# A change to a kernel

A Trainium2 kernel in raw Bass for eight cores. Each change is traced through the code before it is run; then its result is given, and at the end why.

## The inputs

From the reference program:

~~~python
kernel_name = 'mk_macaron_d1_jaxref_2048_49be58'
def setup_inputs(seed: int = 0):
    np.random.seed(seed)
    _w = jnp.asarray
    def _L0_attn_setup():
        import jax, jax.numpy as jnp
        import numpy as np
        HIDDEN = 2048
        KEY = 2048
        EPS = 1e-05
        key = jax.random.key(seed)
        k1, k2, k3 = jax.random.split(key, 3)
        B, S = (4, 2048)
        x = jax.random.normal(k1, (B, S, HIDDEN), dtype=jnp.float32)
        bq = 1.0 / np.sqrt(HIDDEN)
        qkv = jax.random.uniform(k2, (HIDDEN, KEY * 3), minval=-bq, maxval=bq, dtype=jnp.float32)
        bo = 1.0 / np.sqrt(KEY)
        o_proj = jax.random.uniform(k3, (KEY, HIDDEN), minval=-bo, maxval=bo, dtype=jnp.float32)
        gamma = jnp.ones((HIDDEN,), dtype=jnp.float32)
        beta = jnp.zeros((HIDDEN,), dtype=jnp.float32)
        return {'x': x, 'qkv': qkv, 'o_proj': o_proj, 'gamma': gamma, 'beta': beta}
    _L0_attn_in = _L0_attn_setup()
    def _L0_ffn_setup():
        import jax, jax.numpy as jnp
        import numpy as np
        B, S, D, K, R = (4, 2048, 2048, 8, 64)
        key = jax.random.key(seed)
        ks = jax.random.split(key, 7)
        x = jax.random.normal(ks[0], (B, S, D), dtype=jnp.float32)
        U = jax.random.normal(ks[1], (K, D, R), dtype=jnp.float32) * 0.02
        V = jax.random.normal(ks[2], (K, R, D), dtype=jnp.float32) * 0.02
        W1 = jax.random.normal(ks[3], (D, D), dtype=jnp.float32) * 0.02
        b1 = jnp.zeros((D,), dtype=jnp.float32)
        W2 = jax.random.normal(ks[4], (D, K), dtype=jnp.float32) * 0.02
        b2 = jnp.zeros((K,), dtype=jnp.float32)
        return {'x': x, 'U': U, 'V': V, 'W1': W1, 'b1': b1, 'W2': W2, 'b2': b2}
    _L0_ffn_in = _L0_ffn_setup()
    _d = {
        "L0_attn_x": _L0_attn_in["x"],
        "L0_attn_qkv": _L0_attn_in["qkv"],
        "L0_attn_o_proj": _L0_attn_in["o_proj"],
        "L0_attn_gamma": _L0_attn_in["gamma"],
        "L0_attn_beta": _L0_attn_in["beta"],
        "L0_ffn_U": _L0_ffn_in["U"],
        "L0_ffn_V": _L0_ffn_in["V"],
        "L0_ffn_W1": _L0_ffn_in["W1"],
        "L0_ffn_b1": _L0_ffn_in["b1"],
        "L0_ffn_W2": _L0_ffn_in["W2"],
        "L0_ffn_b2": _L0_ffn_in["b2"],
    }
    _x0 = _d["L0_attn_x"]
    _d["L0_attn_x"] = jax.random.normal(jax.random.fold_in(jax.random.key(seed), 1), (8, 2048, 2048), dtype=_x0.dtype)
    del _x0
    return _d
~~~

## The kernel

This version passes the check below. Parts that the changes do not touch are left out, as marked.

~~~python
import numpy as np
import concourse.bass as bass
import concourse.mybir as mybir
from collections import namedtuple
F32 = mybir.dt.float32
BF16 = mybir.dt.bfloat16
AF = mybir.ActivationFunctionType
ALU = mybir.AluOpType
AX = mybir.AxisListType
S = 2048
D = 2048
R = 64
# ... lines 13 to 26 stand in the diff
N_UNIT = 84
MACROS = []
# ... lines 29 to 38 left out
M_O = 34
M_END = len(MACROS)
# ... lines 41 to 68 stand in the diff
        self.pro = []
        for n in range(4):
            for kind, no, sub in (("lns", n, 0), ("lnr", n, 0), ("w", 2 * n, 2), ("lne", n, 0), ("lnr", n, 1),
                                  ("w", 2 * n + 1, 3), ("lne", n, 1)):
# ... lines 73 to 107 stand in the diff
        self.rt = self.h = self.ra = 0
        self.rt_no = {}
        for M in range(M_END + 1):
# ... lines 111 to 129 left out
    def unit(self, kind, no, sub):
        turn = 0
        if kind in ("w", "u"):
            turn = self.turns[sub]
            self.before[kind, no] = self.buf_user[sub]
            self.turns[sub] += 1
        elif kind == "lns":
            turn = tuple(self.turns[:2])
            self.before[kind, no] = tuple(self.buf_user[:2])
# ... lines 139 to 159 stand in the diff
    def place(self):
# ... lines 161 to 191 left out
def build():
    nc = bass.Bass("TRN2", target_bir_lowering=False, dynamic_dma_scratch_size=2048)
    x_h = nc.dram_tensor("x", [S, D], F32, kind="ExternalInput").ap()
    wl_h = nc.dram_tensor("wl", [N_UNIT, 128, 2048], F32, kind="ExternalInput").ap()
    ul_h = nc.dram_tensor("ul", [4, 128, 2048], F32, kind="ExternalInput").ap()
# ... lines 197 to 200 left out
    x1_h = nc.dram_tensor("x1_scratch", [S, D], F32).ap()
    x2_h = nc.dram_tensor("x2_scratch", [S, D], F32).ap()
    ent_h = nc.dram_tensor("w_entries", [N_ENTRY, 128, 4096], BF16).ap()
    uent_h = nc.dram_tensor("u_entries", [4, 128, 4096], BF16).ap()
    yc_h = nc.dram_tensor("y_sums", [8, NQ, 128, 8192], BF16).ap()
    qd_h = nc.dram_tensor("q_split", [8, 128, 8192], BF16).ap()
    kd_h = nc.dram_tensor("k_split", [4, 128, 16384], BF16).ap()
    vd_h = nc.dram_tensor("v_split", [4, 128, 16384], BF16).ap()
# ... lines 209 to 215 stand in the diff
    Bt = at("bt", NQ * 8192, BF16, base)
    ring = at("ring", RING * 4096, BF16, off["ring"])
# ... lines 218 to 222 left out
    vx = at("vx", 4096, F32, off["vx"])
    vz = at("vz", 8192, BF16, off["vx"])
# ... lines 225 to 231 stand in the diff
    w2s = at("w2s", 256, BF16, c0, 1024)
    vec = at("vec", 48, F32, c0, 1536)
# ... lines 234 to 252 left out
    lgb = at("lgb", 512, F32, c0, 3072)
    w2f = at("w2f", 128, F32, off["ev"])
# ... lines 255 to 261 stand in the diff
        if name not in sem:
            sem[name] = nc.alloc_semaphore(name)
        return sem[name]
    prod, p1c, c11d = sm("prod"), sm("p1_copied"), sm("c11_read")
    uev, vev, c22d, c12d, c21d = sm("u_made"), sm("v_made"), sm("c22_made"), sm("c12_made"), sm("c21_made")
    hhi, hlo, rt, radd = sm("c_hi"), sm("c_lo"), sm("router_done"), sm("res_added")
    ld_r = [sm("ld_ring%d" % i) for i in range(4)]
    ld_b = [sm("ld_b%d" % i) for i in range(NQ)]
    ld_x = [sm("ld_xb%d" % i) for i in range(4)]
# ... lines 271 to 277 stand in the diff
    bv2, bsd2, br2, brr = sm("ln_v2"), sm("ln_sd2"), sm("ln_r2"), sm("ln_rr")
    rcp, ltr, ltd, ald = sm("r_copied"), sm("r_tr"), sm("r_logits"), sm("r_step")
    ald_a, atr, zmu, zhi, zlo = sm("r_exp"), sm("alpha_tr"), sm("z_mul"), sm("z_hi"), sm("z_lo")
    rsc = sm("res_scaled")
    um, uad, aex = sm("u_mm"), sm("u_added"), sm("alpha_wide")
# ... lines 283 to 289 left out
    def osf(n):
        return ostf[:, n % 4 * 512:(n % 4 + 1) * 512]
    def halves(kind, n):
        if kind in ("q", "v"):
# ... lines 294 to 299 left out
    def token_tile(tile, s, w, sub=0):
# ... lines 301 to 304 left out
    def consts_block():
# ... lines 306 to 308 left out
        with nc.Block() as blk:
# ... lines 310 to 330 left out
            def _(e):
                e.wait_ge(cwh, 1)
# ... lines 333 to 340 stand in the diff
    fill = [0]
    def sp_ring(e, upto):
# ... lines 343 to 363 left out
    def sp_b(e, tile, q):
        sp_emitted(e, pl.tile_done[tile])
        e.dma_start(out=Bt[:, q * 8192:(q + 1) * 8192], in_=yc_h[tile, q]).then_inc(ld_b[q], 16)
# ... lines 367 to 374 left out
    def sp_load(e, u):
        if u.kind in ("w", "u"):
# ... lines 377 to 379 left out
        elif u.kind == "lns":
            ln, i = divmod(u.no, 8)
            src = (x_h, x1_h, x2_h)[ln]
            for b in range(2):
# ... lines 384 to 391 left out
                e.dma_start(out=xbuf[b][:], in_=src[r * 128:(r + 1) * 128, :]).then_inc(ld_x[b], 16)
    def x1_done(h, p):
        return max(pl.ost_free[pl.ost["u", h, j]][2] for j in range(32) if pl.ost["u", h, j] % 4 == p)
    def x2_done(t, p):
# ... lines 396 to 407 stand in the diff
            else:
                on_pool, k = j < 3, j
                q = (W_EMIT if u.kind == "w" else Y_EMIT)[j][0]
                if u.kind == "w" and 16 <= u.no < 20:
                    i = u.no - 16
                    dst = ent_h[28 + q][:, i * 1024:(i + 1) * 1024]
# ... lines 414 to 418 left out
                elif u.kind == "lne":
# ... lines 420 to 422 left out
                    dst = yc_h[t, q][:, o:o + 1024]
                else:
                    dst = yc_h[4 + u.no // 8, q][:, u.no % 8 * 1024:(u.no % 8 + 1) * 1024]
            if on_pool:
# ... lines 427 to 433 stand in the diff
            return
        n = pl.ost[M, w, s]
        hi_out, hi_tok = w in (C22, C21), w in (C22, C12)
        if mac.kind in ("q", "k"):
# ... lines 438 to 458 left out
        tt = token_tile(mac.tile, s, w)
# ... lines 460 to 475 left out
    def piece(h, hh, j):
        d, tt = divmod(j, 8)
        r = hh % 2 * 4 + tt % 4 + 8 * (tt // 4)
# ... lines 479 to 526 stand in the diff
        p = pl.pos[k]
        e.wait_ge(ld_r[p % RING], 16 * (p // RING + 1))
# ... lines 529 to 532 left out
        first = q in (0, 2, 4)
        for s in range(2):
# ... lines 535 to 537 left out
            elif q == 1:
# ... lines 539 to 544 stand in the diff
                e.wait_ge(c11d, 2 * M + s + 1)
# ... lines 546 to 561 left out
            else:
                for di in range(8):
                    for wl_, yl_ in ((0, 0), (0, 1), (1, 0)):
                        wo = wr + di * 512 + wl_ * 256 + s * 128
                        rhs = bass.AP(Bt, bo + di * 256 + yl_ * 128, [[NQ * 8192, 128], [2048, 4], [1, 128]])
                        mm = e.matmul(out=bank(b), lhsT=ring[:, wo:wo + 128], rhs=rhs,
# ... lines 568 to 576 stand in the diff
        if n:
            e.wait_ge(lne, 2 * n)
        if u.no in LN_AFTER_Z and n % 4 == 0:
            l_free(e, LN_AFTER_Z[u.no])
        for b in range(2):
            for hh in range(2):
                for i in range(2):
                    di = 8 * hh + 4 * u.sub + 2 * r + i
                    c = LB[b] * 512 + hh * 256 + i * 128
                    tr = e.transpose(out=ps[:, c:c + 128], in_=xbuf[b][:, di * 128:(di + 1) * 128],
                                     identity=ident[:])
        tr.then_inc(lnt, 1)
# ... lines 589 to 614 left out
    def pe_alpha(e, t, c):
        e.wait_ge(aex, 4 * t + c + 1)
        if c == 0:
# ... lines 618 to 623 left out
            if t:
                e.wait_ge(uad, 32 * t)
        else:
            e.wait_ge(zmu, 8 * t + 2 * c)
        for th in range(2):
            for tb in range(4):
                o = LB[th] * 512 + tb * 128
                a = c % 2 * 1024 + (th * 4 + tb) * 128
                tr = e.transpose(out=ps[:, o:o + 128], in_=xbuf[0][:, a:a + 128], identity=ident[:])
# ... lines 633 to 650 stand in the diff
    def pe_after(e, k):
        M, q = divmod(k, 7)
        if M and q == 0 and MACROS[M - 1].kind == "h":
            pe_router(e, M - 1, C21)
        if M < M_END and MACROS[M].kind == "h" and q in (2, 5, 6):
# ... lines 656 to 663 stand in the diff
        return vx_tile(w, s) if MACROS[M].kind == "vx" else ctl(pl.ct[M, w, s])
# ... lines 665 to 678 left out
        if mac.kind in ("vx", "o"):
# ... lines 680 to 685 left out
    def act_tick(e, k, s):
        M, q = divmod(k, 7)
# ... lines 688 to 693 left out
        elif q == 1:
            c_wait(e, M, C11, s, False)
# ... lines 696 to 699 left out
            else:
                e.activation(out=c_of(M, C11, s), in_=bank(X[s]), func=AF.Identity).then_inc(c11d, 1)
            act_hi(e, M, C11, s)
# ... lines 703 to 734 stand in the diff
    def ev_done(u):
# ... lines 736 to 772 left out
    def act_stats(e, u, b):
        e.wait_ge(bmv, 2 * u.no + b + 1)
        e.activation(out=sdt[b][:], in_=mvt[b][:, 1:2], func=AF.Sqrt, bias=epst[:], scale=1.0).then_inc(bsd, 1)
# ... lines 776 to 778 left out
    def act_norm(e, u, b):
        e.wait_ge(bnm, 2 * u.no + b + 1)
        e.activation(out=xbuf[b][:], in_=xbuf[b][:], func=AF.Identity, scale=(rrt if u.no // 8 == 1 else rst)[b][:],
                     bias=nmt[b][:]).then_inc(byn, 1)
    def act_bg(e, u, s):
        if u.kind in ("w", "lne"):
            act_emit(e, u, (0, 3)[s], (3, 7)[s])
        elif u.kind == "u":
# ... lines 787 to 800 stand in the diff
    def act_expand(e, t, c):
        if c == 0:
            e.wait_ge(ald, 4 * (t + 1))
            buffer_free(e, pl.before["al", t])
        elif c >= 2:
            e.wait_ge(atr, 8 * t + 2 * c - 2)
        e.activation(out=xbuf[0][:, c % 2 * 1024:(c % 2 + 1) * 1024].rearrange("p (t k r) -> p t k r", k=2, r=64),
                     in_=bass.AP(al, 2 * c, [[64, 128], [8, 8], [1, 2], [0, 64]]), func=AF.Identity).then_inc(aex, 1)
    def act_z(e, t, c):
        for th in range(2):
            n = 8 * t + 2 * c + th
            e.wait_ge(zmu, n + 1)
            o = (c * 2 + th) * 1024
            e.activation(out=vz[:, o:o + 512], in_=lgb[:], func=AF.Identity).then_inc(zhi, 1)
    def act_after(e, k):
# ... lines 816 to 825 stand in the diff
                act_bg(e, pl.ubg[U_AFTER[M], i], 1)
    def dve_lo(e, M, w, s):
        mac = MACROS[M]
        if mac.kind in ("vx", "o"):
            return
        n = pl.ost[M, w, s]
        e.wait_ge(hhi, pl.hn[M, w, s])
        if mac.kind == "h":
            e.scalar_tensor_tensor(out=osl(n)[:, 512:1024], in0=ctl(pl.ct[M, w, s]), scalar=0.0,
                                   in1=osl(n)[:, 0:512], op0=ALU.max, op1=ALU.subtract).then_inc(hlo, 1)
        else:
            hi, lo = halves(mac.kind, n)
            e.tensor_tensor(out=lo, in0=like(mac.kind, ctl(pl.ct[M, w, s])), in1=hi,
                            op=ALU.subtract).then_inc(hlo, 1)
# ... lines 840 to 843 left out
    def dve_tick(e, k, s):
        M, q = divmod(k, 7)
        mac = MACROS[M]
        p1s, us = p1t[:, s * 512:(s + 1) * 512], ut[:, s * 512:(s + 1) * 512]
        b_lo = b_hi = None
# ... lines 849 to 857 stand in the diff
        elif q == 4:
            c = c_of(M, C22, s)
            c_wait(e, M, C22, s, True)
            e.wait_ge(prod, 2 * k + s + 1)
# ... lines 862 to 894 stand in the diff
            e.tensor_tensor(out=lo, in0=src, in1=hi, op=ALU.subtract).then_inc(elv, 1)
    def dve_stats(e, u, b):
        e.wait_ge(ld_x[b], 16 * (u.turn[b] + 1))
        for q in range(4):
            e.bn_stats(out=stat[b][:, 6 * q:6 * (q + 1)], in_=xbuf[b][:, q * 512:(q + 1) * 512]).then_inc(bst, 1)
        e.wait_ge(bst, 4 * (2 * u.no + b + 1))
        e.bn_aggr(out=mvt[b][:], in_=stat[b][:]).then_inc(bmv, 1)
    def dve_scale(e, u, b):
        n = 2 * u.no + b + 1
        e.wait_ge(bsd, n)
        e.reciprocal(out=rst[b][:], in_=sdt[b][:]).then_inc(brs, 1)
        e.wait_ge(brs, n)
        if u.no // 8 != 1:
            e.tensor_scalar(out=nmt[b][:], in0=mvt[b][:, 0:1], scalar1=rst[b][:], scalar2=-1.0, op0=ALU.mult,
                            op1=ALU.mult).then_inc(bnm, 1)
            return
        t = u.no - 8 + 8 * b
        e.tensor_scalar(out=avec[:, t:t + 1], in0=rst[b][:], scalar1=1.0, scalar2=None, op0=ALU.add)
        e.tensor_scalar(out=nvec[:, t:t + 1], in0=mvt[b][:, 0:1], scalar1=rst[b][:], scalar2=-1.0, op0=ALU.mult,
                        op1=ALU.mult)
        e.tensor_scalar(out=v2t[b][:], in0=mvt[b][:, 1:2], scalar1=rst[b][:], scalar2=rst[b][:], op0=ALU.mult,
                        op1=ALU.mult).then_inc(bv2, 1)
    def dve_second(e, u, b):
# ... lines 918 to 921 left out
        e.tensor_scalar(out=rrt[b][:], in0=r2t[b][:], scalar1=rst[b][:], scalar2=None, op0=ALU.mult).then_inc(brr, 1)
        e.wait_ge(brr, n)
# ... lines 924 to 942 stand in the diff
    al3 = al[:].rearrange("p (t k) -> p t k", k=8)
# ... lines 944 to 954 left out
        src = bass.AP(ps, RB[th] * 512, [[4096, 128], [16, 4], [1, 8], [8, 2]])
# ... lines 956 to 972 left out
    def dve_z(e, t, c):
        for th in range(2):
            n = 8 * t + 2 * c + th
            v = vx[:, (c * 2 + th) * 512:(c * 2 + th + 1) * 512]
            e.wait_ge(atr, n + 1)
            if n % 8:
                e.wait_ge(zlo, n)
            if c == 0 and th == 0:
                e.wait_ge(c11d, 2 * (VX_MACRO[t] + 1))
                e.wait_ge(c21d, 2 * (VX_MACRO[t] + 1))
            e.tensor_tensor(out=lgb[:], in0=bank(LB[th]), in1=v, op=ALU.mult).then_inc(zmu, 1)
            e.wait_ge(zhi, n + 1)
            o = (c * 2 + th) * 1024
            e.tensor_tensor(out=vz[:, o + 512:o + 1024], in0=lgb[:], in1=vz[:, o:o + 512],
                            op=ALU.subtract).then_inc(zlo, 1)
    VX_MACRO = [M for M in range(M_END) if MACROS[M].kind == "vx"]
    def dve_u_stage(e, h):
        for j in range(32):
# ... lines 991 to 1001 stand in the diff
            t = FF_TILE.index(MACROS[M].tile)
# ... lines 1003 to 1007 left out
            elif q == 3:
                dve_logit_sum(e, t, 1)
# ... lines 1010 to 1022 stand in the diff
            e.tensor_tensor(out=lo, in0=src, in1=hi, op=ALU.subtract).then_inc(elp, 1)
    def pool_res(e, M, w):
        for s in range(2):
            n = pl.ost[M, w, s]
            c = ctl(pl.ct[M, w, s])
            e.wait_ge({C11: c11d, C22: c22d, C12: c12d, C21: c21d}[w], 2 * M + s + 1)
            e.wait_ge(ld_o[n % 4], ld_o_count(n))
            tt = token_tile(MACROS[M].tile, s, w)
            for ts in range(2):
                r = osf(n)[:, ts * 256:(ts + 1) * 256]
                e.tensor_scalar(out=r, in0=r, scalar1=avec[:, tt + ts:tt + ts + 1], scalar2=nvec[:, tt + ts:tt + ts + 1],
                                op0=ALU.mult, op1=ALU.add).then_inc(rsc, 1)
            e.wait_ge(rsc, 2 * pl.hn[M, w, s])
# ... lines 1036 to 1044 stand in the diff
            for i in range(8):
                pool_emit(e, pl.ubg[U_AFTER[M], i])
    def first_block():
        K0, K1 = 0, 7 * M_O
        pro = pl.pro
        with nc.Block() as blk:
            @blk.sync
            def _(e):
# ... lines 1053 to 1072 stand in the diff
                for k in range(K0, K1):
                    sp_tick(e, k)
                for s in range(2):
                    sp_tile(e, M_O - 1, C21, s)
# ... lines 1077 to 1083 stand in the diff
                    if u.kind == "lnr":
                        pe_round(e, u, 0)
                        pe_round(e, u, 1)
                for k in range(K0, K1):
                    pe_tick(e, k)
# ... lines 1089 to 1113 stand in the diff
                for u in pro:
                    if u.kind in ("w", "lne"):
# ... lines 1116 to 1249 left out
    def av_block():
# ... lines 1251 to 1258 left out
        with nc.Block() as blk:
            @blk.sync
            def _(e):
# ... lines 1262 to 1281 left out
                for n in range(16):
                    if n == 8:
# ... lines 1284 to 1290 stand in the diff
                    pr, dv = divmod(n, 8)
                    m, sub = divmod(dv, 2)
                    if pr == 0 and sub == 0:
                        e.wait_ge(ld_v[m], 16)
                    for i, (g, hh) in enumerate(((pr, 0), (pr, 1), (pr + 2, 0), (pr + 2, 1))):
# ... lines 1296 to 1309 left out
                        mm.then_inc(amm, 1)
            @blk.scalar
            def _(e):
                for n in range(16):
                    old = pl.av[n - 1] if n else None
                    for i in range(4):
                        e.wait_ge(amm, 4 * n + i + 1)
# ... lines 1317 to 1323 stand in the diff
            @blk.vector
# ... lines 1325 to 1334 left out
    def last_block():
# ... lines 1336 to 1338 left out
        with nc.Block() as blk:
# ... lines 1340 to 1360 left out
            def _(e):
# ... lines 1362 to 1369 stand in the diff
                for c in range(4):
# ... lines 1371 to 1374 left out
            def _(e):
# ... lines 1376 to 1383 stand in the diff
                dve_u_stage(e, h)
# ... lines 1385 to 1401 left out
    half = w.shape[1] // 2
# ... lines 1403 to 1435 left out
~~~

## The check

Each version is built for the chip and then run in the instruction-level simulator with its race detector on. The run must end, and the outputs must be finite and agree with the reference within bounds. A version can fail by a data race, a semaphore race, a deadlock, NaN or inf, wrong values, a read of memory that it has not written, or a refusal by the build. The simulator fills memory that was never written with NaN and refuses most reads of bytes that still belong to an earlier tile.

## Change 1, to the kernel above

~~~diff
--- before.py
+++ after.py
@@ -13,14 +13,15 @@
 K = 8
 EPS = 1e-5
 SCALE = float(np.float32(1.0) / np.sqrt(np.float32(D)))
-RING = 4
+RING = 3
+EST = 8
 NQ = 7
 W_EMIT = ((0, 0), (1, 1), (6, 3), (4, 3), (3, 2), (2, 0), (5, 1))
 W_SUMS = ((3, 3, 2, "add", 0), (2, 0, 2, "sub", 0), (0, 3, 0, "sub", 1), (1, 1, 0, "sub", 3))
 Y_EMIT = ((0, 0), (1, 2), (5, 3), (4, 0), (3, 1), (2, 3), (6, 2))
 Y_SUMS = ((0, 1, 0, "sub", 0), (1, 3, 1, "sub", 0), (3, 3, 0, "sub", 1), (2, 2, 3, "sub", 3))
 Macro = namedtuple("Macro", "kind gemm tile m")
-Unit = namedtuple("Unit", "kind no sub e0 p0 v0 c0 turn")
+Unit = namedtuple("Unit", "kind no sub p0 v0 c0 turn")
 C11, C22, C12, C21 = range(4)
 ENTRY = {"W1": 0, "Q": 35, "K": 63, "V": 91, "O": 119}
 N_ENTRY = 147
@@ -41,28 +42,38 @@
 U_AFTER = {6: 0, 11: 1, 48: 2, M_END: 3}
 ALPHA_IN = {5: 0, 10: 1, 47: 2}
 FF_TILE = (0, 1, 6, 7)
-LN_START = ((0, 4), (44, 8), (84, 12), (268, 16), (298, 20))
-W_START = ((24, 35, 20), (40, 42, 31), (64, 70, 41), (75, 77, 47), (79, 83, 57), (104, 127, 61))
+LN_START = ((0, 4), (44, 8), (84, 12), (268, 16), (297, 20))
+W_START = ((24, 34, 20), (41, 42, 30), (64, 70, 39), (76, 77, 45), (79, 83, 54), (104, 130, 58))
 W_EARLY = {0: 10, 1: 11, 3: 12, 5: 13, 6: 14, 8: 15, 10: 16, 11: 17, 13: 18, 15: 19}
-U_WORK = {0: 33, 1: 49}
-def bg_kinds(k):
+U_WORK = {0: 31, 1: 46}
+def bg_kinds(h):
+    k, s = divmod(h, 2)
     work = []
     for k0, pair in LN_START:
-        if k0 <= k < k0 + 20:
-            n, st = divmod(k - k0, 5)
-            work.append((("lns", pair + n, 0), ("lnr", pair + n, 0), ("lne", pair + n, 0), ("lnr", pair + n, 1),
-                         ("lne", pair + n, 1))[st])
-    if k in W_EARLY:
-        work.append(("w", W_EARLY[k], 2 + W_EARLY[k] % 2))
-    if 20 <= k < 24:
-        work.append(("u", k - 20, k % 2))
-    for k0, k1, no in W_START:
-        if k0 <= k < k1:
-            work.append(("w", no + k - k0, (no + k - k0) % 2))
+        n, st = divmod(h - 2 * k0, 10)
+        if 0 <= n < 4:
+            if st == 0:
+                work.append(("lns", pair + n, 0, (0, 1, 2)))
+            elif st == 3:
+                work.append(("lnr", pair + n, 0, (0, 1)))
+            elif st == 5:
+                work.append(("lne", pair + n, 0, (0, 1)))
+            elif st == 7:
+                work.append(("lnr", pair + n, 1, (0, 1)))
+            elif st == 9:
+                work.append(("lne", pair + n, 1, (0, 1)))
+    if s:
+        if k in W_EARLY:
+            work.append(("w", W_EARLY[k], 2 + W_EARLY[k] % 2, (0, 1)))
+        if 20 <= k < 24:
+            work.append(("u", k - 20, k % 2, (0, 1)))
+        for k0, k1, no in W_START:
+            if k0 <= k < k1:
+                work.append(("w", no + k - k0, (no + k - k0) % 2, (0, 1)))
     return work
 class Plan:
     def __init__(self):
-        self.e = self.p = self.v = self.c = 0
+        self.p = self.v = self.c = 0
         self.turns = [0] * 4
         self.buf_user = [None] * 4
         self.before = {}
@@ -73,35 +84,38 @@
                 self.pro.append(self.unit(kind, no, sub))
         for no in (8, 9):
             self.pro.append(self.unit("w", no, 2 + no % 2))
-        self.bg = {}
-        self.ubg = {}
-        for k in range(7 * M_O):
-            if k % 7 == 0 and k // 7 in ALPHA_IN:
-                self.use_for_alpha(ALPHA_IN[k // 7])
-            self.bg[k] = [self.unit(*b) for b in bg_kinds(k)]
-            if k % 7 == 0 and U_AFTER.get(k // 7) in U_WORK:
-                h = U_AFTER[k // 7]
-                for i in range(8):
-                    self.ubg[h, i] = self.unit("w", U_WORK[h] + i, (U_WORK[h] + i) % 2)
+        self.pro_parts = []
+        late = []
+        for u in self.pro:
+            if u.kind == "lns":
+                self.pro_parts += [(u, 0), (u, 1), (u, 2)]
+            elif u.kind == "lnr":
+                self.pro_parts += late + [(u, 0), (u, 1)]
+                late = []
+            else:
+                self.pro_parts += [(u, 0)] + late
+                late = [(u, 1)]
+        self.pro_parts += late
+        self.half, self.ubg = {}, {}
+        self.units_in(0, 7 * M_O)
         self.av = [self.unit("ave", n, 0) for n in range(16)]
-        for k in range(7 * M_O, 7 * M_END):
-            if k % 7 == 0 and k // 7 in ALPHA_IN:
-                self.use_for_alpha(ALPHA_IN[k // 7])
-            self.bg[k] = [self.unit(*b) for b in bg_kinds(k)]
+        self.units_in(7 * M_O, 7 * M_END)
         self.use_for_alpha(3)
+        self.emissions()
+        self.e_places()
         self.tile_done, self.w_done, self.u_done = {}, {}, {}
         for u in self.pro + self.ticks() + self.av + list(self.ubg.values()):
             if u.kind == "lne":
                 ln, i = divmod(u.no, 8)
                 t = (0, 2, 6)[ln] + i // 4
-                self.tile_done[t] = max(self.tile_done.get(t, 0), u.e0 + 7)
+                self.tile_done[t] = max(self.tile_done.get(t, 0), self.no_of[u][-1] + 1)
             elif u.kind == "ave":
                 t = 4 + u.no // 8
-                self.tile_done[t] = max(self.tile_done.get(t, 0), u.e0 + 7)
+                self.tile_done[t] = max(self.tile_done.get(t, 0), self.no_of[u][-1] + 1)
             elif u.kind == "w":
-                self.w_done[u.no] = u.e0 + 7
+                self.w_done[u.no] = self.no_of[u][-1] + 1
             elif u.kind == "u":
-                self.u_done[u.no] = u.e0 + 4
+                self.u_done[u.no] = self.no_of[u][-1] + 1
         self.ost, self.ct, self.hn = {}, {}, {}
         self.ost_free, self.ct_free = [], []
         self.st_o, self.st_c = [0] * 4, [0] * 4
@@ -139,21 +153,63 @@
             for b in range(2):
                 self.turns[b] += 1
                 self.buf_user[b] = ("ln", no)
-        u = Unit(kind, no, sub, self.e, self.p, self.v, self.c, turn)
+        u = Unit(kind, no, sub, self.p, self.v, self.c, turn)
         if kind in ("w", "lne", "ave"):
-            self.e += 7
             self.p += 3
             self.v += 4
             self.c += 4
         elif kind == "u":
-            self.e += 4
             self.p += 2
             self.v += 2
         if kind in ("w", "u"):
             self.buf_user[sub] = ("w", self.p, self.v)
         return u
+    def units_in(self, k0, k1):
+        for h in range(2 * k0, 2 * k1):
+            self.half.setdefault(h, [])
+            if h % 14 == 0 and h // 14 in ALPHA_IN:
+                self.use_for_alpha(ALPHA_IN[h // 14])
+            for kind, no, sub, halves in bg_kinds(h):
+                u = self.unit(kind, no, sub)
+                for part in halves:
+                    self.half.setdefault(h + part, []).append((u, part))
+            if h % 14 == 1 and U_AFTER.get(h // 14) in U_WORK:
+                t = U_AFTER[h // 14]
+                for i in range(8):
+                    self.ubg[t, i] = self.unit("w", U_WORK[t] + i, (U_WORK[t] + i) % 2)
     def ticks(self):
-        return [u for k in sorted(self.bg) for u in self.bg[k]]
+        return [u for h in sorted(self.half) for u, part in self.half[h] if part == 0]
+    def emissions(self):
+        self.no_of, self.e = {}, 0
+        for u, part in self.pro_parts:
+            self.emitted(u, part)
+        for k in range(7 * M_END):
+            if k == 7 * M_O:
+                for u in self.av:
+                    self.emitted(u, 0)
+                    self.emitted(u, 1)
+            for h in (2 * k, 2 * k + 1):
+                for u, part in self.half[h]:
+                    self.emitted(u, part)
+            if k % 7 == 0 and U_AFTER.get(k // 7) in U_WORK:
+                for i in range(8):
+                    self.emitted(self.ubg[U_AFTER[k // 7], i], 0)
+                    self.emitted(self.ubg[U_AFTER[k // 7], i], 1)
+    def emitted(self, u, part):
+        if u.kind in ("w", "u", "lne", "ave"):
+            count = 2 if u.kind == "u" else (3, 4)[part]
+            self.no_of.setdefault(u, []).extend(range(self.e, self.e + count))
+            self.e += count
+    def e_places(self):
+        self.slot, self.turn_of, self.upto = [], [], []
+        uses, free = [0] * EST, 0
+        for n in range(self.e):
+            in_av = self.no_of[self.av[0]][0] <= n <= self.no_of[self.av[15]][-1]
+            free = (free + 1) % (4 if in_av else EST)
+            self.slot.append(free)
+            self.turn_of.append(uses[free])
+            uses[free] += 1
+            self.upto.append(tuple(uses))
     def use_for_alpha(self, t):
         self.before["al", t] = self.buf_user[0]
         self.buf_user[0] = ("al", t)
@@ -209,7 +265,7 @@
     pt_h = nc.dram_tensor("pt_split", [4, 128, 16384], BF16).ap()
     base = 2176
     sizes = (("ring", 114688), ("p1u", 147456), ("ct", 155648), ("ost", 163840), ("vx", 172032), ("xb", 188416),
-             ("ev", 204800), ("est", 212992), ("const", 221184))
+             ("ev", 139264), ("est", 204800), ("const", 221184))
     off = {n: base + o for n, o in sizes}
     def at(name, cols, dt, where, more=0):
         return nc.alloc_sbuf_tensor_at(name, [128, cols], dt, offset=where + more, align_bytes=4)
@@ -225,7 +281,8 @@
     xbuf = [at("xb0", 2048, F32, off["xb"]), at("xb1", 2048, F32, off["xb"], 8192),
             at("xb2", 2048, F32, off["vx"]), at("xb3", 2048, F32, off["vx"], 8192)]
     ev = at("ev", 2048, F32, off["ev"])
-    est = at("est", 4096, BF16, off["est"])
+    est = at("est", EST * 1024, BF16, off["est"])
+    eva = at("ev_av", 2048, F32, off["est"], 8192)
     c0 = off["const"]
     ident = at("ident", 128, F32, c0)
     maskt = at("maskt", 128, F32, c0, 512)
@@ -255,7 +312,8 @@
     ps = nc.alloc_psum_tensor("ps", [128, 4096], F32)
     def bank(b):
         return ps[:, b * 512:(b + 1) * 512]
-    X, Y, RB, LB = (0, 1), (2, 3), (4, 5), (6, 7)
+    X, Y, RB, LB, UB = (0, 1), (2, 3), (4, 5), (6, 7), (6, 7, 2, 3)
+    U_MACRO = {h: M for M, h in U_AFTER.items()}
     pl = Plan()
     sem = {}
     def sm(name):
@@ -271,7 +329,7 @@
     ld_o = [sm("ld_ost%d" % i) for i in range(4)]
     st_o = [sm("st_ost%d" % i) for i in range(4)]
     st_c = [sm("st_ct%d" % i) for i in range(4)]
-    st_e = [sm("st_est%d" % i) for i in range(4)]
+    st_e = [sm("st_est%d" % i) for i in range(EST)]
     ehi, elp, elv, cmb = sm("e_hi"), sm("e_lo_pool"), sm("e_lo_dve"), sm("sums")
     bst, bmv, bsd, brs, bnm, byn = (sm("ln_stats"), sm("ln_mv"), sm("ln_sd"), sm("ln_rs"), sm("ln_nm"), sm("ln_y"))
     lnt, lne = sm("ln_tr"), sm("ln_evict")
@@ -333,8 +391,8 @@
                 e.tensor_tensor(out=w2v[:, :, 8:16], in0=f2v, in1=w2v[:, :, 0:8], op=ALU.subtract)
     seen = {}
     def sp_emitted(e, upto):
-        for p in range(4):
-            n = (upto - p + 3) // 4
+        for p in range(EST):
+            n = pl.upto[upto - 1][p]
             if n > seen.get(p, 0):
                 seen[p] = n
                 e.wait_ge(st_e[p], 16 * n)
@@ -396,12 +454,13 @@
         last = M_O + 4 * t + 3
         return max(pl.ct_free[pl.ct[M, w, s]][2] for M in range(M_O, last + 1) for w in range(4) for s in range(2)
                    if pl.ct[M, w, s] % 4 == p)
-    def sp_store(e, u):
+    def sp_store(e, u, part=None):
         if u.kind not in ("w", "u", "lne", "ave"):
             return
-        for j in range(4 if u.kind == "u" else 7):
-            n = u.e0 + j
-            src = est[:, n % 4 * 1024:(n % 4 + 1) * 1024]
+        lo, mid, hi = (0, 2, 4) if u.kind == "u" else (0, 3, 7)
+        for j in range(mid if part == 1 else lo, mid if part == 0 else hi):
+            n = pl.no_of[u][j]
+            src = est[:, pl.slot[n] * 1024:(pl.slot[n] + 1) * 1024]
             if u.kind == "u":
                 dst = uent_h[u.no][:, j * 1024:(j + 1) * 1024]
                 on_pool, k = j < 2, j
@@ -427,7 +486,7 @@
                 e.wait_ge(elp, u.p0 + k + 1)
             else:
                 e.wait_ge(elv, u.v0 + k + 1 - (2 if u.kind == "u" else 3))
-            e.dma_start(out=dst, in_=src).then_inc(st_e[n % 4], 16)
+            e.dma_start(out=dst, in_=src).then_inc(st_e[pl.slot[n]], 16)
     def sp_tile(e, M, w, s):
         mac = MACROS[M]
         if mac.kind in ("h", "vx"):
@@ -479,48 +538,55 @@
         return h[r * 128:(r + 1) * 128, d * 512:(d + 1) * 512]
     def sp_u_stage(e, h):
         src, dst = ((x_h, x1_h), (x2_h, out_h))[h // 2]
-        if (h, 0) in pl.ubg:
+        work = (h, 0) in pl.ubg
+        if work:
             sp_load(e, pl.ubg[h, 0])
         for j in range(35):
             if j < 32:
                 n = pl.ost["u", h, j]
                 free_wait(e, pl.ost_free, n)
                 e.dma_start(out=osf(n), in_=piece(src, h, j)).then_inc(ld_o[n % 4], 16)
-            if j % 4 == 3 and j >= 7 and (h, 0) in pl.ubg:
+            if work and j % 4 == 0 and j < 28:
+                sp_load(e, pl.ubg[h, j // 4 + 1])
+            if work and j % 4 == 3 and j >= 7:
                 sp_store(e, pl.ubg[h, j // 4 - 1])
             if j >= 3:
                 n = pl.ost["u", h, j - 3]
                 e.wait_ge(uad, 32 * h + j - 2)
                 e.dma_start(out=piece(dst, h, j - 3), in_=osf(n)).then_inc(st_o[n % 4], 16)
-            if j % 4 == 3 and j < 31 and (h, 0) in pl.ubg:
-                sp_load(e, pl.ubg[h, j // 4 + 1])
             if j % 8 == 7:
                 sp_ring(e, pl.pos["u", h, j // 8] + RING)
-        if (h, 7) in pl.ubg:
+        if work:
             sp_store(e, pl.ubg[h, 7])
     def sp_tick(e, k):
         M, q = divmod(k, 7)
+        first = k in (0, 7 * M_O)
         if k % 7 == 1 and M in U_AFTER:
             sp_u_stage(e, U_AFTER[M])
         if k:
             e.wait_ge(prod, 2 * k)
             sp_ring(e, min(pl.pos[k - 1] + RING, pl.pos[7 * M_O]) if k < 7 * M_O else pl.pos[k - 1] + RING)
-            pm, pq = divmod(k - 1, 7)
-            if k != 7 * M_O:
-                for u in pl.bg[k - 1]:
-                    sp_store(e, u)
-            if pm + 1 < M_END and pm != M_O - 1 and MACROS[pm + 1].tile != MACROS[pm].tile:
-                sp_b(e, MACROS[pm + 1].tile, pq)
-            w = {1: C11, 4: C22, 5: C12, 6: C21}.get(pq)
-            if w is not None and k != 7 * M_O:
-                for s in range(2):
-                    sp_tile(e, pm, w, s)
+        for u, part in pl.half[2 * k + 1]:
+            if u.kind in ("w", "u") and part == 0 and k:
+                sp_load(e, u)
+        for u, part in pl.half[2 * k - 1] if k and not first else ():
+            sp_store(e, u, part)
         if MACROS[M].kind == "o" and q in (1, 3, 4, 5):
             for s in range(2):
                 sp_res(e, M, {1: C11, 3: C22, 4: C12, 5: C21}[q], s)
-        if k + 1 != 7 * M_O and k + 1 in pl.bg:
-            for u in pl.bg[k + 1]:
+        if not first:
+            pm, pq = divmod(k - 1, 7)
+            w = {1: C11, 4: C22, 5: C12, 6: C21}.get(pq)
+            if w is not None:
+                for s in range(2):
+                    sp_tile(e, pm, w, s)
+        for u, part in pl.half.get(2 * k + 2, []):
+            if u.kind == "lns" and part == 0 and k + 1 not in (7 * M_O, 7 * M_END):
                 sp_load(e, u)
+        for u, part in pl.half[2 * k]:
+            sp_store(e, u, part)
+        if not first and pm + 1 < M_END and pm != M_O - 1 and MACROS[pm + 1].tile != MACROS[pm].tile:
+            sp_b(e, MACROS[pm + 1].tile, pq)
     def pe_tick(e, k):
         M, q = divmod(k, 7)
         mac = MACROS[M]
@@ -539,6 +605,8 @@
                 e.wait_ge(p1c, 2 * M + s + 1)
             elif q == 2 and M:
                 e.wait_ge(c21d, 2 * (M - 1) + s + 1)
+                if M in U_AFTER:
+                    e.wait_ge(uad, 32 * (U_AFTER[M] + 1))
             elif q == 3:
                 e.wait_ge(uev, 2 * M + s + 1)
             elif q == 4:
@@ -568,9 +636,9 @@
                                       start=(first and di == 0 and wl_ == 0 and yl_ == 0),
                                       stop=(di == 7 and wl_ == 1), skip_group_check=True)
             mm.then_inc(prod, 1)
-            for u in pl.bg[k]:
+            for u, part in pl.half[2 * k + s]:
                 if u.kind == "lnr":
-                    pe_round(e, u, s)
+                    pe_round(e, u, part)
     def pe_round(e, u, r):
         n = 4 * u.no + 2 * u.sub + r
         e.wait_ge(byn, 2 * (u.no + 1))
@@ -633,18 +701,19 @@
             tr.then_inc(atr, 1)
     def pe_u_stage(e, h):
         e.wait_ge(zlo, 8 * (h + 1))
+        e.wait_ge(c21d, 2 * U_MACRO[h])
         for d in range(4):
             p = pl.pos["u", h, d]
             e.wait_ge(ld_r[p % RING], 16 * (p // RING + 1))
             for tt in range(8):
                 j = 32 * h + 8 * d + tt
-                if 8 * d + tt >= 2:
-                    e.wait_ge(uad, j - 1)
+                if 8 * d + tt >= 4:
+                    e.wait_ge(uad, j - 3)
                 for c in range(4):
                     z = (c * 2 + tt // 4) * 1024 + tt % 4 * 128
                     uo = p % RING * 4096 + c * 1024
                     for zl_, ul_ in ((0, 0), (0, 1), (1, 0)):
-                        mm = e.matmul(out=bank(LB[tt % 2]), lhsT=vz[:, z + zl_ * 512:z + zl_ * 512 + 128],
+                        mm = e.matmul(out=bank(UB[tt % 4]), lhsT=vz[:, z + zl_ * 512:z + zl_ * 512 + 128],
                                       rhs=ring[:, uo + ul_ * 512:uo + ul_ * 512 + 512],
                                       start=(c == 0 and zl_ == 0 and ul_ == 0), stop=(c == 3 and zl_ == 1))
                 mm.then_inc(um, 1)
@@ -656,8 +725,8 @@
             pe_router(e, M, {2: C11, 5: C22, 6: C12}[q])
         if M < M_END and MACROS[M].kind == "vx" and q in (2, 3):
             pe_logits(e, FF_TILE.index(MACROS[M].tile), q - 2)
-        if M in ALPHA_IN and 1 <= q <= 4:
-            pe_alpha(e, ALPHA_IN[M], q - 1)
+        if M in ALPHA_IN and 2 <= q <= 5:
+            pe_alpha(e, ALPHA_IN[M], q - 2)
         if q == 0 and M in U_AFTER and M < M_END:
             pe_u_stage(e, U_AFTER[M])
     def c_of(M, w, s):
@@ -703,32 +772,32 @@
         elif q in (4, 5, 6):
             act_hi(e, M, {4: C22, 5: C12, 6: C21}[q], s)
     def e_view(kind, no, sub, j, n, lo):
-        b = ev if kind in ("lne", "ave") else xbuf[sub]
+        b = {"lne": ev, "ave": eva}.get(kind) or xbuf[sub]
         i = j if kind == "u" else (W_EMIT if kind == "w" else Y_EMIT)[j][1]
         if kind in ("lne", "ave"):
             i = (0, 2, 1, 3)[i]
         elif kind == "w":
             i = (0, 2, 1, 3)[i]
         src = b[:, i * 512:(i + 1) * 512]
-        o = n % 4 * 1024
+        o = pl.slot[n] * 1024
         if kind == "w":
             return src.rearrange("p (a b) -> p a b", b=256), bass.AP(est, o + lo * 256,
-                                                                      [[4096, 128], [512, 2], [1, 256]])
+                                                                      [[EST * 1024, 128], [512, 2], [1, 256]])
         if kind == "lne":
             return src.rearrange("p (a b) -> p a b", b=128), bass.AP(est, o + lo * 128,
-                                                                      [[4096, 128], [256, 4], [1, 128]])
+                                                                      [[EST * 1024, 128], [256, 4], [1, 128]])
         return src, est[:, o + lo * 512:o + (lo + 1) * 512]
     def act_emit(e, u, j0, j1):
         for j in range(j0, j1):
-            n = u.e0 + j
+            n = pl.no_of[u][j]
             if u.kind in ("w", "u"):
                 e.wait_ge(ld_x[u.sub], 16 * (u.turn + 1))
             elif j < 3:
                 e.wait_ge(lne, ev_done(u))
             if u.kind != "u" and j >= 3:
                 e.wait_ge(cmb, u.c0 + j - 2)
-            if n >= 4:
-                e.wait_ge(st_e[n % 4], 16 * (n // 4))
+            if pl.turn_of[n]:
+                e.wait_ge(st_e[pl.slot[n]], 16 * pl.turn_of[n])
             src, dst = e_view(u.kind, u.no, u.sub, j, n, 0)
             e.activation(out=dst, in_=src, func=AF.Identity).then_inc(ehi, 1)
     LN_E = 2 * 4 * 24
@@ -787,14 +856,14 @@
             act_emit(e, u, 2 * s, 2 * s + 2)
         elif u.kind == "lnr":
             act_round(e, u, s)
-        elif u.kind == "lns":
-            act_stats(e, u, s)
-            if s and u.no // 8 == 1:
+        elif u.kind == "lns" and s == 2:
+            act_stats(e, u, 0)
+            act_stats(e, u, 1)
+            if u.no // 8 == 1:
                 act_second(e, u, 0)
                 act_second(e, u, 1)
-            if s:
-                act_norm(e, u, 0)
-                act_norm(e, u, 1)
+            act_norm(e, u, 0)
+            act_norm(e, u, 1)
     def act_softmax(e, t):
         e.wait_ge(ald, 4 * t + 2)
         e.activation(out=al[:], in_=lt[:], func=AF.Exp).then_inc(ald_a, 1)
@@ -816,10 +885,10 @@
         M, q = divmod(k, 7)
         if M < M_END and MACROS[M].kind == "vx" and q == 4:
             act_softmax(e, FF_TILE.index(MACROS[M].tile))
-        if M in ALPHA_IN and q <= 3:
-            act_expand(e, ALPHA_IN[M], q)
         if M in ALPHA_IN and 1 <= q <= 4:
-            act_z(e, ALPHA_IN[M], q - 1)
+            act_expand(e, ALPHA_IN[M], q - 1)
+        if M in ALPHA_IN and 2 <= q <= 5:
+            act_z(e, ALPHA_IN[M], q - 2)
         if q == 0 and U_AFTER.get(M) in U_WORK:
             for i in range(8):
                 act_bg(e, pl.ubg[U_AFTER[M], i], 0)
@@ -849,9 +918,7 @@
         if mac.kind == "h":
             b_lo = vec[:, 2 * mac.m + s:2 * mac.m + s + 1]
             b_hi = vec[:, 8 + 2 * mac.m + s:9 + 2 * mac.m + s]
-        if q == 1:
-            dve_lo(e, M, C11, s)
-        elif q == 2:
+        if q == 2:
             e.wait_ge(p1c, 2 * M + s + 1)
             e.wait_ge(prod, 2 * k + s + 1)
             dve_sum(e, us, bank(Y[s]), p1s, b_lo).then_inc(uev, 1)
@@ -862,33 +929,36 @@
             dve_sum(e, c, bank(X[s]), p1s, b_hi).then_inc(vev, 1)
             e.wait_ge(vev, 2 * M + s + 1)
             e.tensor_tensor(out=c, in0=bank(Y[s]), in1=c, op=ALU.add).then_inc(c22d, 1)
-            dve_lo(e, M, C22, s)
         elif q == 5:
             c_wait(e, M, C12, s, True)
             e.wait_ge(uev, 2 * M + s + 1)
             e.wait_ge(prod, 2 * k + s + 1)
             e.tensor_tensor(out=c_of(M, C12, s), in0=bank(X[s]), in1=us, op=ALU.add).then_inc(c12d, 1)
-            dve_lo(e, M, C12, s)
         elif q == 6:
             c_wait(e, M, C21, s, True)
             e.wait_ge(prod, 2 * k + s + 1)
             dve_sum(e, c_of(M, C21, s), bank(Y[s]), p1s, b_hi).then_inc(c21d, 1)
-            dve_lo(e, M, C21, s)
+        h = 2 * k + s - 1
+        if h >= 0:
+            pm, pq = divmod(h // 2, 7)
+            w = {1: C11, 4: C22, 5: C12, 6: C21}.get(pq)
+            if w is not None and h != 14 * M_O - 1:
+                dve_lo(e, pm, w, h % 2)
     def blocks_of(u):
-        b = ev if u.kind in ("lne", "ave") else xbuf[u.sub]
+        b = {"lne": ev, "ave": eva}.get(u.kind) or xbuf[u.sub]
         return [b[:, i * 512:(i + 1) * 512] for i in (0, 2, 1, 3)]
     def dve_sums(e, u):
         bl = blocks_of(u)
-        e.wait_ge(ehi, u.e0 + 3)
+        e.wait_ge(ehi, pl.no_of[u][2] + 1)
         e.wait_ge(elp, u.p0 + 3)
         for n, (o, a, b, op, raw) in enumerate(W_SUMS if u.kind == "w" else Y_SUMS):
             if raw:
                 e.wait_ge(cmb, u.c0 + raw)
             e.tensor_tensor(out=bl[o], in0=bl[a], in1=bl[b],
                             op=ALU.add if op == "add" else ALU.subtract).then_inc(cmb, 1)
-    def dve_elo(e, u):
-        for j in range(2 if u.kind == "u" else 3, 4 if u.kind == "u" else 7):
-            n = u.e0 + j
+    def dve_elo(e, u, j0=None, j1=None):
+        for j in range(j0 or (2 if u.kind == "u" else 3), j1 or (4 if u.kind == "u" else 7)):
+            n = pl.no_of[u][j]
             e.wait_ge(ehi, n + 1)
             src, hi = e_view(u.kind, u.no, u.sub, j, n, 0)
             lo = e_view(u.kind, u.no, u.sub, j, n, 1)[1]
@@ -924,19 +994,17 @@
         e.tensor_scalar(out=nmt[b][:], in0=mvt[b][:, 0:1], scalar1=rrt[b][:], scalar2=-1.0, op0=ALU.mult,
                         op1=ALU.mult).then_inc(bnm, 1)
     def dve_bg(e, u, s):
-        if u.kind in ("w", "lne"):
-            if s:
-                dve_elo(e, u)
-            else:
-                dve_sums(e, u)
+        if u.kind in ("w", "lne") and s:
+            dve_sums(e, u)
+            dve_elo(e, u)
         elif u.kind == "u" and s:
             dve_elo(e, u)
+        elif u.kind == "lns" and s < 2:
+            dve_stats(e, u, s)
         elif u.kind == "lns":
-            dve_stats(e, u, s)
-            if s:
-                dve_scale(e, u, 0)
-                dve_scale(e, u, 1)
-            if s and u.no // 8 == 1:
+            dve_scale(e, u, 0)
+            dve_scale(e, u, 1)
+            if u.no // 8 == 1:
                 dve_second(e, u, 0)
                 dve_second(e, u, 1)
     lt3 = lt[:].rearrange("p (t k) -> p t k", k=8)
@@ -991,11 +1059,16 @@
             n = pl.ost["u", h, j]
             e.wait_ge(ld_o[n % 4], ld_o_count(n))
             e.wait_ge(um, 32 * h + j + 1)
-            e.scalar_tensor_tensor(out=osf(n), in0=bank(LB[j % 2]), scalar=0.5, in1=osf(n), op0=ALU.mult,
+            e.scalar_tensor_tensor(out=osf(n), in0=bank(UB[j % 4]), scalar=0.5, in1=osf(n), op0=ALU.mult,
                                    op1=ALU.add).then_inc(uad, 1)
-            if j % 4 == 3 and (h, j // 4) in pl.ubg:
-                dve_bg(e, pl.ubg[h, j // 4], 0)
-                dve_bg(e, pl.ubg[h, j // 4], 1)
+            if (h, 0) in pl.ubg:
+                u = pl.ubg[h, j // 4]
+                if j % 4 == 1:
+                    dve_sums(e, u)
+                elif j % 4 == 2:
+                    dve_elo(e, u, 3, 5)
+                elif j % 4 == 3:
+                    dve_elo(e, u, 5, 7)
     def dve_after(e, k):
         M, q = divmod(k, 7)
         if M < M_END and MACROS[M].kind == "vx":
@@ -1010,13 +1083,13 @@
                 dve_softmax_a(e, t)
             elif q == 4:
                 dve_softmax_b(e, t)
-        if M in ALPHA_IN and 1 <= q <= 4:
-            dve_z(e, ALPHA_IN[M], q - 1)
+        if M in ALPHA_IN and 2 <= q <= 5:
+            dve_z(e, ALPHA_IN[M], q - 2)
         if q == 0 and M in U_AFTER and M < M_END:
             dve_u_stage(e, U_AFTER[M])
     def pool_emit(e, u):
         for j in range(2 if u.kind == "u" else 3):
-            n = u.e0 + j
+            n = pl.no_of[u][j]
             e.wait_ge(ehi, n + 1)
             src, hi = e_view(u.kind, u.no, u.sub, j, n, 0)
             lo = e_view(u.kind, u.no, u.sub, j, n, 1)[1]
@@ -1036,9 +1109,10 @@
             e.tensor_tensor(out=c, in0=c, in1=osf(n), op=ALU.add).then_inc(radd, 1)
     def pool_tick(e, k):
         M, q = divmod(k, 7)
-        for u in pl.bg[k]:
-            if u.kind in ("w", "u", "lne"):
-                pool_emit(e, u)
+        for h in (2 * k, 2 * k + 1):
+            for u, part in pl.half[h]:
+                if u.kind in ("w", "u", "lne") and part == 0:
+                    pool_emit(e, u)
         if MACROS[M].kind == "o" and q in (1, 4, 5, 6):
             pool_res(e, M, {1: C11, 4: C22, 5: C12, 6: C21}[q])
         if q == 0 and U_AFTER.get(M) in U_WORK:
@@ -1053,20 +1127,13 @@
                 sp_load(e, pro[0])
                 sp_load(e, pro[2])
                 sp_load(e, pro[5])
-                for n in range(4):
-                    sp_store(e, pro[7 * n + 2])
-                    sp_load(e, pro[7 * n + 9] if n < 3 else pro[28])
-                    sp_store(e, pro[7 * n + 3])
-                    sp_store(e, pro[7 * n + 5])
-                    sp_load(e, pro[7 * n + 12] if n < 3 else pro[29])
-                    if n < 3:
-                        sp_load(e, pro[7 * n + 7])
-                    else:
-                        sp_load(e, pl.bg[0][0])
-                    sp_store(e, pro[7 * n + 6])
-                sp_store(e, pro[28])
-                sp_store(e, pro[29])
-                sp_load(e, pl.bg[0][1])
+                for u, part in pl.pro_parts:
+                    sp_store(e, u, part)
+                    if u.kind == "w" and part == 0 and u.no % 2 and u.no < 8:
+                        sp_load(e, pro[7 * (u.no // 2) + 7] if u.no < 7 else pl.half[0][0][0])
+                    elif u.kind == "w" and part == 1 and u.no < 8:
+                        sp_load(e, pro[(28, 29)[u.no % 2] if u.no >= 6 else 7 * (u.no // 2) + (9, 12)[u.no % 2]])
+                sp_load(e, pl.half[1][-1][0])
                 for q in range(NQ):
                     sp_ring(e, min(q + 1, RING))
                     sp_b(e, 0, q)
@@ -1077,7 +1144,7 @@
                 for p in range(4):
                     e.wait_ge(st_o[p], max(f[2] for f in pl.ost_free[:pl.ost[M_O, C11, 0]]
                                            if f[0] == "st_o" and f[1] == p))
-                sp_emitted(e, pl.av[0].e0)
+                sp_emitted(e, pl.no_of[pl.av[0]][0])
             @blk.tensor
             def _(e):
                 for u in pro:
@@ -1089,25 +1156,23 @@
                     pe_after(e, k)
             @blk.scalar
             def _(e):
-                for u in pro:
-                    act_bg(e, u, 0)
-                    act_bg(e, u, 1)
+                for u, part in pl.pro_parts:
+                    act_bg(e, u, part)
                 for k in range(K0, K1):
                     for s in range(2):
                         act_tick(e, k, s)
-                        for u in pl.bg[k]:
-                            act_bg(e, u, s)
+                        for u, part in pl.half[2 * k + s]:
+                            act_bg(e, u, part)
                     act_after(e, k)
             @blk.vector
             def _(e):
-                for u in pro:
-                    dve_bg(e, u, 0)
-                    dve_bg(e, u, 1)
+                for u, part in pl.pro_parts:
+                    dve_bg(e, u, part)
                 for k in range(K0, K1):
                     for s in range(2):
                         dve_tick(e, k, s)
-                        for u in pl.bg[k]:
-                            dve_bg(e, u, s)
+                        for u, part in pl.half[2 * k + s]:
+                            dve_bg(e, u, part)
                     dve_after(e, k)
             @blk.gpsimd
             def _(e):
@@ -1284,7 +1349,7 @@
                         e.wait_ge(amm, 4 * 8)
                         load_diag(3)
                     sp_store(e, pl.av[n])
-                sp_emitted(e, pl.av[15].e0 + 7)
+                sp_emitted(e, pl.no_of[pl.av[15]][-1] + 1)
             @blk.tensor
             def _(e):
                 for n in range(16):
@@ -1317,7 +1382,7 @@
                         if old:
                             e.wait_ge(elp, old.p0 + 3)
                             e.wait_ge(elv, old.v0 + 4)
-                        e.activation(out=ev[:, i * 512:(i + 1) * 512], in_=bank(n % 2 * 4 + i),
+                        e.activation(out=eva[:, i * 512:(i + 1) * 512], in_=bank(n % 2 * 4 + i),
                                      func=AF.Identity).then_inc(ecopy, 1)
                     e.wait_ge(ecopy, 4 * (n + 1))
                     act_emit(e, pl.av[n], 0, 7)
@@ -1362,8 +1427,8 @@
                 for k in range(K0, K1):
                     for s in range(2):
                         act_tick(e, k, s)
-                        for u in pl.bg[k]:
-                            act_bg(e, u, s)
+                        for u, part in pl.half[2 * k + s]:
+                            act_bg(e, u, part)
                     act_after(e, k)
                 act_expand(e, t, 0)
                 act_expand(e, t, 1)
@@ -1376,8 +1441,8 @@
                 for k in range(K0, K1):
                     for s in range(2):
                         dve_tick(e, k, s)
-                        for u in pl.bg[k]:
-                            dve_bg(e, u, s)
+                        for u, part in pl.half[2 * k + s]:
+                            dve_bg(e, u, part)
                     dve_after(e, k)
                 for c in range(4):
                     dve_z(e, t, c)
~~~

### Trace

1. The diff, in order.
- Constants: `RING` 4→3, `EST = 8`, `Unit` loses `e0`; `LN_START`, `W_START` and `U_WORK` shift; `bg_kinds` now works in half ticks.
- Plan: `pro_parts`, `half`, `units_in`, `emissions` (fills `no_of`), `e_places` (fills `slot`, `turn_of`, `upto`).
- SBUF: `ev` moves to 139264, `est` grows to 8 slots at 204800, and the new `eva` lies over est slots 4 to 7.
- `UB` adds banks 2, 3 to the U stage; `U_MACRO`; `st_e` has 8 semaphores; `sp_emitted` uses `upto`.
- `sp_store` takes a part; `sp_u_stage` and `sp_tick` are reordered.
- PE: a `uad` wait at q 2, rounds by half, alpha one tick later, four U banks.
- ACT: emission numbers come from `no_of`; lns work moves to part 2; expand and z shift.
- DVE: `dve_lo` moves from inline to one half tick later; `dve_bg` and `dve_u_stage` are re-split.
- Pool, `first_block` and `last_block` loops follow the halves; `av_block` only takes `no_of` and `eva`.

2. SBUF. bt is 7·8192·2 = 114688 bytes. The ring is 3·8192 = 24576, ending at 139264, where `ev` starts; 8192 more gives 147456 = p1u. xb ends at 204800, and est takes 8·2048 = 16384, ending at 221184 = const. The end is unchanged, so space closes. `eva` covers 212992..221184, which is est slots 4..7.

3. Do slots 4..7 collide with `eva`? `e_places` uses `(free + 1) % (4 if in_av else EST)`, so av emissions stay in 0..3. Before the av block, `sp_emitted(e, pl.no_of[pl.av[0]][0])` waits for every earlier store. That closes the entry. On the way out, `sp_emitted(e, pl.no_of[pl.av[15]][-1] + 1)` covers the av stores.

4. Slot reuse. For n = 0..7 the slots are 1..7, 0 with turn 0, so there is no wait. n = 8 takes slot 1, turn 1, and waits `st_e[1] >= 16`, the store of n = 0. One store per slot is in flight, which agrees with the Trainium skill's DMA page: one semaphore per in-flight slot.

5. Does ACT issue emissions in the order `emissions` numbers them? The prologue uses `pro_parts` in both. Then come halves 2k and 2k+1, then `ubg` when k % 7 == 0, as `act_after` does. They match.

6. Do `c0` and `v0` (creation order) match DVE order around `ubg`? A unit begun at half 85 would run its part 1 after the ubg work although created before it. `W_START` has (41, 42, 30) and (76, 77, 45), so nothing starts at k = 42 or 77, and LN ranges 44..64 and 84..104 miss both. Unit 30's part 1 is half 84, ahead of `dve_after(42)`. Unit numbers run 20..29, 30, 31..38, 39..44, 45, 46..53, 54..57, 58..83: all 84.

7. Is tile 6 emitted before its `sp_b`? LN 19 ends at half 2·268 + 40 = 576, tick 288. M = 42 loads its first Bt part in tick 288 (k−1 = 287, pm = 41, pq = 0). In that tick `sp_store` for `half[576]` precedes `sp_b`. Tile 2 is the same at tick 64: LN 11 ends at half 128. No cycle here.

8. PSUM banks 2, 3 in the U stage. The writer waits `e.wait_ge(c21d, 2 * U_MACRO[h])`; for h = 0 that is 12, all reads of Y through M = 5. Reuse inside the stage waits `uad >= j - 3`. The next Y product at q 2 waits `uad >= 32 * (U_AFTER[M] + 1)`. Ordered.

9. Alpha. Unit 44 (sub 0, k = 69) finishes in half 140, while `act_expand(e, 1, 0)` now runs after tick 71 and waits `buffer_free`. That is in order. `pe_u_stage` at M = 6 waits `zlo >= 8`, and z finishes in M = 5 after q 5.

10. The moved `dve_lo`. Removed: four inline calls at q 1, 4, 5, 6. Added at the end of `dve_tick`: `h = 2 * k + s - 1`, then `if w is not None and h != 14 * M_O - 1: dve_lo(e, pm, w, h % 2)`. First trips: k = 0, s = 0 gives h = −1, skipped; k = 1, s = 1 gives h = 2, (0, C11, 0); k = 2, s = 0 gives h = 3, (0, C11, 1). A middle trip: k = 7, s = 0 gives h = 13, (0, C21, 1). These are right, each one half later.

11. Does the delay starve a ct slot? C21 s0 at q 6 takes the slot of C22 s0 (4 slots, 8 tiles a macro), whose lo half now runs at q 4, s 1. C11 s1 of the next macro takes that of C12 s1, made at q 6, s 0. Each is earlier in DVE order.

12. The last trip of the first block. M_O = 34, K1 = 238. k = 237, s = 1 gives h = 474: `dve_lo(33, C21, 0)`. The pair (33, C21, 1) has h = 475 = 14·34 − 1. It would come up at k = 238, s = 0, in the block after av, and exactly that value is excluded. So it has to be called elsewhere. The vector body of `first_block` in the diff ends with `dve_after(e, k)` and is followed at once by `@blk.gpsimd`; there is no call. `dve_after` shows only router, softmax, z and U work, and the av vector body is unchanged from code that had no need of one. The lo half of (33, C21, 1) is therefore never made.

13. Does anything need it? `dve_lo` returns early only for kinds vx and o. M = 33 directly precedes the o macros; the list at lines 29 to 38 is left out. M = 0..9 are the two FF tiles, whose vx stands at 4 and 9, so 10..33 are 24 macros, two tiles of q, k, v in four parts each. All of these make `lo` halves and increment `hlo`. The SP queue ends the block with `for s in range(2): sp_tile(e, M_O - 1, C21, s)`, which stores the split halves. Its `hlo` wait is in left-out lines 438 to 458, but a store of the low half is most likely ordered by `hlo`, with the count `pl.hn`. That increment would come from the missing instruction. The DVE finishes its list, SP waits for ever, and the block never ends.

14. Even without that wait, `hlo` would stay one short for every later h macro, since `pl.hn` counts the missing tile. The next waits on those counts would stick or pass a tile late.

15. Weighing. The slots, numbering, banks and tile timing close. The missing low half of the last C21 tile before the o phase is certain on every schedule, and is met as SP stalls at the end of the first block. A deadlock is forecast. The remaining doubt is the unseen wait in `sp_tile`; without it, stale low halves would be stored instead.

Verdict before the run: it deadlocks (chance of passing: 4 in 100).

### Result

The version deadlocked.

~~~text
DeadlockException: Deadlock detected!
simulate(): machine quiescent with 5 timeline(s) still parked — deadlock:
  Core 0: PL waits for ACT, ACT waits for PL.
  Core 0: PL is stuck at I-29658 (EventSemaphore, just after kernel.py:1096): barrier_Pool_Activation_PE_DVE_SP_gather (Sem96) is 3 and must be >= 4. ACT I-32361 (Drain, just after kernel.py:1277) would add 1, but comes 213 instructions after I-29650, where ACT is stuck; 12 more instructions would add to it.
  Core 0: ACT is stuck at I-29650 (EventSemaphore, just before kernel.py:1283): barrier_Pool_Activation_PE_DVE_SP_release (Sem97) is 0 and must be >= 1. PL I-29659 (EventSemaphore) would add 4, but comes 1 instruction after I-29658, where PL is stuck; 3 more instructions would add to it.
  Core 0: SP is stuck at I-3613 (EventSemaphore, just before kernel.py:511): c_lo (Sem109) is 255 and must be >= 256. DVE I-48875 (TensorScalarPtr, kernel.py:903) would add 1, but comes 944 instructions after I-29654, where DVE is stuck; 63 more instructions would add to it.
  Core 0: PE is stuck at I-29652 (EventSemaphore, just after kernel.py:627): barrier_Pool_Activation_PE_DVE_SP_release (Sem97) is 0 and must be >= 1. PL I-29659 (EventSemaphore) would add 4, but comes 1 instruction after I-29658, where PL is stuck; 3 more instructions would add to it.
  Core 0: DVE is stuck at I-29654 (EventSemaphore, just before kernel.py:1301): barrier_Pool_Activation_PE_DVE_SP_release (Sem97) is 0 and must be >= 1. PL I-29659 (EventSemaphore) would add 4, but comes 1 instruction after I-29658, where PL is stuck; 3 more instructions would add to it.
~~~

## Trying a fix

Step 12 found this fault. SP's c_lo line (255, must be >= 256) is the wait step 13 inferred. The 32 h, q, k and v macros before M_O make 256 low halves; (33, C21, 1) is the missing one. DVE has reached the block barrier, and only its later part holds the next increment.

~~~diff
--- before.py
+++ after.py
@@ -1175,4 +1175,5 @@
                             dve_bg(e, u, part)
                     dve_after(e, k)
+                dve_lo(e, M_O - 1, C21, 1)
             @blk.gpsimd
             def _(e):
~~~

The call makes the 256th c_lo increment before DVE reaches the block barrier; its c_hi count comes from ACT at q 6, so no cycle arises. The exclusion of h = 475 keeps it from running twice. The last macro before M_END is by count a vx, which needs no low half. No space changes. The av and last blocks have not run yet; a hidden race around eva or the four U banks is the main doubt. Chance of passing: 77 in 100.

The patched version passed the check.

The run confirms that one call after the first block's vector loop cures the fault; the patched version was not run on a chip. It adds the missing work and no other order, and gives up no part of the change. The same call could stand at the end of `dve_tick`, limited to k = 237, s = 1. The count of 32 macros and the vx before M_END rest on the left-out macro list.

## Why change 1 failed

The deciding rule comes from the code and the message: a wait inside a block needs its increment issued before that block's barrier. Before the change, `dve_lo(e, M, C21, s)` stood inline in q 6, so each tile's low half was made in its own tick and none could fall past the end of a block. A chip would hang as well (not run), since the increment is absent from the program before the barrier.

The trace in hindsight. Step 12 decided it, by carrying the shifted index to the block's last half tick and finding h = 475 excluded with no call after the loop. Step 13 rested on left-out lines for the `hlo` wait in `sp_tile` and for the macro kinds; the result settles the wait. The follow-on in step 14 was never reached in the failing version, which stops earlier; the patched version ends its run, so the later blocks' waits are met with the call added.

To carry over. When work is shifted one half tick later across a loop, run the last index of each block by hand: a value that the guard skips needs its own call before the block's barrier, for instance after the loop, if a wait in that block counts it.
